# A change to a kernel

A Trainium2 kernel in raw Bass. Each change is traced through the code before it is run; then its result is given, and at the end why.

## The inputs

The reference program's inputs, by name, type and shape:

~~~text
L0_attn_a_x: float32 [8, 256, 128]
L0_attn_a_Mq: float32 [128, 512]
L0_attn_a_Mk: float32 [128, 512]
L0_attn_a_Mv: float32 [128, 128]
L0_attn_b_wq: float32 [128, 128]
L0_attn_b_w_down: float32 [128, 64]
L0_attn_b_wk_up: float32 [64, 128]
L0_attn_b_wv_up: float32 [64, 128]
L0_attn_b_wo: float32 [128, 128]
L0_ffn_w_gate: float32 [128, 8]
L0_ffn_b_gate: float32 [8]
L0_ffn_W1: float32 [8, 128, 512]
L0_ffn_b1: float32 [8, 512]
L0_ffn_W2: float32 [8, 512, 128]
L0_ffn_b2: float32 [8, 128]
~~~

## The kernel

This version passes the check below. Parts that the changes do not touch are left out, as marked.

~~~python
from contextlib import ExitStack
import numpy as np
import concourse.bass as bass
from concourse import mybir
ALU = mybir.AluOpType
ACT = mybir.ActivationFunctionType
AX = mybir.AxisListType
F32 = mybir.dt.float32
BF16 = mybir.dt.bfloat16
I32 = mybir.dt.int32
U32 = mybir.dt.uint32
P = 128
D = 128
B = 8
T = 256
NT = B * T // P
EPS = 1e-5
HA = 8
KA = 64
VA = D // HA
RT = T // HA
SCALE_A = 1.0 / 8.0
NE = 8
# ... lines 24 to 26 left out
REGION = NT * P
# ... lines 28 to 31 left out
HB = 16
DB = D // HB
LAT = 64
# ... lines 35 to 38 left out
class Chain:
    def __init__(self, eng, sem):
        self.eng, self.sem, self.base, self.k = eng, sem, 0, 0
    def inc(self, ins):
        ins.then_inc(self.sem, 1)
        self.k += 1
    def wait(self):
        self.eng.wait_ge(self.sem, self.base + self.k)
    def link(self, ins):
        self.inc(ins)
        self.wait()
    def restart(self, base):
        self.base, self.k = base, 0
def build(nc, x_in, Mq_in, Mk_in, Mv_in, wq_in, wdown_in, wkup_in, wvup_in, wo_in,
          wg_in, bg_in, W1_in, b1_in, W2_in, b2_in, cst_in, sel_in, out, xs_dram):
    with ExitStack() as ctx:
        def sb(name, shape, dt=F32):
            return ctx.enter_context(nc.sbuf_tensor(name, shape, dt))
        def sem(name):
            return ctx.enter_context(nc.semaphore(name))
# ... lines 59 to 63 left out
        def const(name):
# ... lines 65 to 74 left out
        xb = sb("xb", [D, 2, T])
        QT = sb("QT", [P, 2, HA, P])
        keys = sb("keys", [P, 2 * 2 * 4 * HA * RT])
# ... lines 78 to 91 left out
        zeros = sb("zeros", [P, D])
# ... lines 93 to 103 left out
        tiles = sb("tiles", [P, 4, NE])
        both = sb("both", [P, 2])
# ... lines 106 to 116 left out
        row = sb("row", [P, SLOTS], I32)
# ... lines 118 to 123 left out
        token = sb("token", [P, TURN, 1], U32)
        xgT = sb("xgT", [D, 2, P])
        W1s = sb("W1s", [D, 2, MLP])
# ... lines 127 to 133 stand in the diff
        wkv = sb("wkv", [LAT, 2 * D])
        wo = sb("wo", [D, D])
        latT = sb("latT", [LAT, T])
# ... lines 137 to 139 left out
        qs = sb("qs", [P, 2, 2, HB, 64], BF16)
        ks = sb("ks", [P, 2, 2, HB, 64], BF16)
        vst = sb("vst", [P, 2, 2, D])
        Vb = sb("Vb", [P, 2, 2, HB, 32])
        nm = sb("nm", [P, 2, HB])
        nmr = sb("nmr", [P, 2, HB])
        ms = sb("ms", [P, 2, P], BF16)
        mT = sb("mT", [P, 2, P], BF16)
        rsum = sb("rsum", [P, 2, HB])
        OTb = vs[:, :, :, :, :].rearrange("p s h c n -> p (s h c n)").rearrange(
            "p (a q t) -> p a q t", a=2, t=T)
        spare = OT[:, :, :, :, :].rearrange("p h j s i -> p (h j s i)").rearrange("p (k u c) -> p k u c", k=2, u=2)
# ... lines 152 to 158 stand in the diff
        S4 = ctx.enter_context(nc.psum_tensor("S4", [P, 4, 512], F32))
        S = [S4[:, 0:2, :], S4[:, 2:4, :]]
        loaded = sem("loaded")
# ... lines 162 to 173 left out
        a_scores = sem("a_scores")
# ... lines 175 to 183 left out
        for n in range(2):
            ffn.append({k: sem(f"f{n}_{k}") for k in
                        ("logits", "chain", "chain1", "chain2", "exp", "counts", "rank", "totals", "pos",
                         "table", "padded", "scat0", "scat1",
                         "in0", "in1", "xt", "xgT", "w", "h", "hTa", "hTd", "y", "yo",
# ... lines 189 to 195 stand in the diff
        sel_loaded = sem("sel_loaded")
        w_loaded = sem("w_loaded")
        pool_const = sem("pool_const")
# ... lines 199 to 201 left out
        slots_zero = sem("slots_zero")
        named = sem("named")
        flat = nc.dram_tensor("rows", (CHUNKS * P * P,), F32).ap()
# ... lines 205 to 211 stand in the diff
                copies.append((t[:, :, u, :, 48:64], mask))
        copies.append((identb[:, :], ident))
        def own(n, c):
            return n == 3 or (n == 1 and isinstance(c, int) and c >= B - 2)
        def normed(n, c, p):
            if own(n, c):
                return yg[:, 2 * c:2 * c + 2, 0:D]
            return xnb[:, p, :, 0:D]
        def rows_of(n, c, p):
            if own(n, c):
                return yg[:, 2 * c:2 * c + 2, :]
            return xnb[:, p, :, :]
        def waits(eng, s, value):
            if not isinstance(value, int) or value > 0:
                eng.wait_ge(s, value)
        def live(tile):
            return not isinstance(tile, int) or 0 <= tile < SLOTS
        def there(b):
            return not isinstance(b, int) or 0 <= b < B
        def b_rounds(eng, round_):
# ... lines 232 to 236 left out
            for b in range(5, B + 1):
# ... lines 238 to 241 left out
        def b_parts(eng, chain, p, k):
# ... lines 243 to 250 left out
            for i in range(2):
# ... lines 252 to 257 left out
                else:
                    chain.inc(eng.tensor_tensor(part(i, 2), view(rest2, i), part(i, 1), ALU.subtract))
            chain.wait()
        def hidden(par, c):
            return S4[:, 2 * par + c // 2, (c % 2) * P:(c % 2 + 1) * P]
# ... lines 263 to 276 left out
        def ffn_return(eng, n, odd):
# ... lines 278 to 280 left out
            for c in range(odd, B, 2):
                eng.dma_start(yg[:, 2 * c:2 * c + 2, 0:D],
                              y_dram[c * T:(c + 1) * T, :].rearrange("(u p) d -> p u d", p=P)
                              ).then_inc(gathered[c], 16)
        @block.sync
        def _(sp):
            def load_x(g):
                sp.dma_start(x[:, 4 * g:4 * g + 4, :], x_view[:, 4 * g:4 * g + 4, :]).then_inc(x_loaded[g], 16)
            load_x(0)
            sp.dma_start(Mq[:, :], Mq_in).then_inc(loaded, 16)
            load_x(1)
# ... lines 292 to 298 stand in the diff
            sp.dma_start(wkv[:, D:2 * D], wvup_in).then_inc(b_loaded, 16)
            sp.dma_start(wo[:, :], wo_in).then_inc(b_loaded, 16)
            sp.dma_start(wg[:, :], wg_in).then_inc(w_loaded, 16)
            sp.dma_start(bg[:, :], bg_in.unsqueeze(0).to_broadcast([P, NE])).then_inc(w_loaded, 16)
            sp.dma_start(W1[:, :, :], W1_in.rearrange("e d m -> d e m")).then_inc(w_loaded, 16)
            sp.dma_start(W2[:, :, :, :], W2_in.rearrange("e (c p) d -> p e c d", p=P)).then_inc(w_loaded, 16)
            sp.dma_start(b1[:, :, :].rearrange("p e c -> p (e c)"), b1_in.rearrange("e (c p) -> p (e c)", p=P),
                         allow_slow_non_contiguous=True).then_inc(w_loaded, 16)
            sp.dma_start(b2[:, :, :], b2_in.unsqueeze(0).to_broadcast([P, NE, D])).then_inc(w_loaded, 16)
            sp.wait_ge(pool_const, 1)
            sp.dma_start(flat.rearrange("(p k d) -> p k d", p=P, d=D),
                         zeros[:, :].unsqueeze(1).to_broadcast([P, CHUNKS, D])).then_inc(slots_zero, 16)
            def ffn_loads(n):
                f = ffn[n]
                sp.wait_ge(f["scat0"], 16 * NT // 2)
                sp.wait_ge(f["scat1"], 16 * NT // 2)
                sp.wait_ge(f["table"], 1)
                def load(s, par):
                    at = sp.value_load(row[0:1, bass.ds(s, 1)], min_val=0, max_val=ROWS - P)
                    waits(sp, f["xgT"], s - 1)
                    sp.dma_start(xg[:, par, :], rows[bass.ds(at, P), :]).then_inc(f[f"in{par}"], 16)
                load(0, 0)
                load(1, 1)
                with sp.Fori(1, SLOTS // 2) as k:
# ... lines 323 to 325 left out
            for n in range(2):
                ffn_loads(n)
                ffn_return(sp, n, 0)
            for c in range(0, B, 2):
                sp.wait_ge(ffn[1]["x"], 2 * c + 2)
                sp.dma_start(out_view[:, 2 * c:2 * c + 2, :], x[:, 2 * c:2 * c + 2, :]).then_inc(stored, 16)
            sp.wait_ge(stored, 16 * B)
        def evacuate_a(eng, p, i, bank):
            copy = eng.tensor_copy if eng.engine == mybir.EngineType.DVE else eng.copy
            j0 = 4 * bank
            if i == 0:
                src = pb[bank][:, :].rearrange("p (j t) -> p j t", j=4)
# ... lines 338 to 340 left out
            if i == 1:
                src = pb[bank][:, :].rearrange("p (j s i) -> p j s i", j=4, s=4)
                return copy(KH[:, p, :, j0:j0 + 4, :].rearrange("p s j i -> p j s i"), src)
            src = pb[bank][:, 0:HA * 32].rearrange("p (j c d) -> p j c d", j=HA, c=2)
# ... lines 345 to 347 left out
        def _(dve):
# ... lines 349 to 357 left out
            def norm_apply(n, c, p):
                s = norm[n]
                dve.wait_ge(s["rstd"], c + 1)
                if own(n, c):
                    if n == 1:
                        dve.wait_ge(copied, len(copies))
                elif isinstance(c, int) and c < 2:
                    if n > 0:
                        dve.wait_ge(norm[n - 1]["xt"], B)
# ... lines 367 to 379 left out
            def route_logits(n, c, p, bank):
# ... lines 381 to 397 left out
                dve.tensor_tensor(pair[:, :], onehot[:, 0, :], onehot[:, 1, :], ALU.add).then_inc(f["counts"], 1)
# ... lines 399 to 436 left out
            def a_step(b, hp, p, lag, nxt):
                g = b * 4 + hp
                dve.wait_ge(a_scores, g + 1)
# ... lines 440 to 487 left out
            dve.tensor_copy(yg[:, :, D:D + 1], const("tokens").unsqueeze(2)).then_inc(named, 1)
# ... lines 489 to 511 left out
            def ffn_table(n):
                f = ffn[n]
                chain = Chain(dve, f["chain"])
                link = chain.link
# ... lines 516 to 530 left out
                dve.scalar_tensor_tensor(out=row[:, :], in0=const("slots"), scalar=float(P), in1=row_f[:, :],
                                         op0=ALU.mult, op1=ALU.add).then_inc(f["table"], 1)
            def ffn_pads(n):
                f = ffn[n]
                chain = Chain(dve, f["padded"])
                link = chain.link
# ... lines 537 to 551 left out
            def ffn_tiles(n):
                f = ffn[n]
                dve.wait_ge(f["table"], 1)
                def step(s, turn_at, held):
                    par, before, e = turn_at % 2, held, None
                    if live(s - 1) and before is None:
                        before = dve.value_load(expert[0:1, bass.ds(s - 1, 1)], min_val=0, max_val=NE - 1)
                    if live(s):
                        e = dve.value_load(expert[0:1, bass.ds(s, 1)], min_val=0, max_val=NE - 1)
                    if live(s + 1):
                        dve.wait_ge(f["xt"], s + 2)
                        waits(dve, f["h"], s)
# ... lines 564 to 566 left out
                    if live(s):
                        dve.wait_ge(f["h"], s + 1)
                        waits(dve, f["y"], s - 1)
                        for c in range(MC // 2, MC):
                            last = dve.tensor_scalar(hT[:, par, c, :], hidden(par, c),
                                                     b1[:, bass.ds(e, 1), c:c + 1].squeeze(1), 0.0, ALU.add, ALU.max)
                        last.then_inc(f["hTd"], 1)
                    if live(s - 1):
                        dve.wait_ge(f["y"], s)
                        if isinstance(s, int):
                            waits(dve, f[f"out{1 - par}"], 16 * ((s - 1) // 2))
                        else:
                            dve.wait_ge(f[f"out{1 - par}"], (s - 1 - (1 - par)) * 8)
                        dve.tensor_tensor(yo[:, 1 - par, :], pb[2 - par][:, 0:D], b2[:, bass.ds(before, 1), :].squeeze(1),
                                          ALU.add).then_inc(f["yo"], 1)
                    return e
                slot_steps(dve, step, SLOTS)
            def ffn_add(n, c):
                f = ffn[n]
                dve.wait_ge(gathered[c], 16 * n + 16)
                for t in (2 * c, 2 * c + 1):
                    dve.scalar_tensor_tensor(out=x[:, t, :], in0=yg[:, t, 0:D], scalar=route_p[:, 0, t:t + 1],
                                             in1=x[:, t, :], op0=ALU.mult, op1=ALU.add).then_inc(f["x"], 1)
            dve.wait_ge(ffn[0]["chain1"], 6 * B)
# ... lines 591 to 595 left out
            def b_turn(b, i, src, done):
                dve.wait_ge(bs["latT"] if i == 0 else bs["v"], b + 1)
                cos = const("cos").rearrange("p (u d) -> p u d", u=2)
                sin = const("sin").rearrange("p (u r) -> p u r", u=2)
                for u in range(2):
                    v = src(u).rearrange("p (h d) -> p h d", d=DB)
                    o = [turn[:, k, i, u, :].rearrange("p (h d) -> p h d", d=DB) for k in range(2)]
                    c = cos[:, u, :].unsqueeze(1).to_broadcast([P, HB, DB])
                    sn = sin[:, u, 0:DB].unsqueeze(1).to_broadcast([P, HB, DB])
                    dve.tensor_tensor(o[0], v, c, ALU.mult)
# ... lines 606 to 615 stand in the diff
                for t, hi, mid in ((qs, (0, 1), (2, 3)), (ks, (0, 2), (1, 3))):
                    v = t[:, p, :, :, :].rearrange("p u h c -> p (u h) c")
                    dst = v[:, :, 8 * hi[1]:8 * hi[1] + 32].rearrange("p n (m d) -> p n m d", d=8)[:, :, 0:4:3, :]
                    dve.tensor_copy(dst, v[:, :, 0:8].unsqueeze(2).to_broadcast([P, 2 * HB, 2, 8]))
                    last = dve.tensor_copy(v[:, :, 8 * mid[1]:8 * mid[1] + 8], v[:, :, 8 * mid[0]:8 * mid[0] + 8])
                last.then_inc(bs["rep"], 1)
# ... lines 622 to 635 stand in the diff
                dve.reciprocal(rsum[:, u, :], o[:, :, DB]).then_inc(bs["rsum"], 1)
                dve.wait_ge(bs["rsum"], b * 2 + u + 1)
                waits(dve, bs["at"], b)
                dve.tensor_tensor(att[:, u, :].rearrange("p (h d) -> p h d", d=DB), o[:, :, 0:DB],
                                  rsum[:, u, :].unsqueeze(2).to_broadcast([P, HB, DB]), ALU.mult
                                  ).then_inc(bs["att"], 1)
            def b_turn_q(b):
                dve.wait_ge(bs["p1"], b + 1)
                if not isinstance(b, int) or b > 1:
                    dve.wait_ge(bs["split"], b)
                b_turn(b, 0, lambda u: pb[0][:, u * D:(u + 1) * D], bs["turnq"])
            def b_turn_k(b):
                dve.wait_ge(bs["p2"], b + 1)
                b_turn(b, 1, lambda u: pb[0][:, 2 * u * D:(2 * u + 1) * D], bs["turnk"])
            def b_round(b, p):
# ... lines 651 to 654 left out
                        norm_stats(3, c, c)
                b_router(b, 0, (6, 7), router_first)
                if isinstance(b, int) and b == 7:
# ... lines 658 to 664 stand in the diff
                    norm_stats(3, b - 3, (b - 3) % 2)
                if l: b_normal(b - 1, 0)
                if isinstance(b, int) and b == 7:
                    norm_apply(3, 4, 0)
                b_router(b, 0, (5, 6), router_second)
# ... lines 670 to 676 stand in the diff
                if isinstance(b, int) and b == 7:
                    norm_apply(3, 5, 1)
                b_router(b, 1, (7,), router_second)
# ... lines 680 to 685 left out
                if l:
                    dve.wait_ge(bs["at"], b)
                    dve.tensor_copy(attT[:, :, :], pb[1][:, 0:T].rearrange("p (u t) -> p u t", u=2)
# ... lines 689 to 694 left out
                if l:
                    dve.wait_ge(bs["y"], b)
                    xs = x[:, bass.ds((b - 1) * 2, 2), :]
                    dve.tensor_tensor(xs, xs, pb[1][:, 0:T].rearrange("p (u c) -> p u c", u=2), ALU.add
# ... lines 699 to 707 left out
            def b_router(b, point, rounds, what):
                if isinstance(b, int) and b in rounds:
                    what(1, router_at(b, point))
            chain0 = Chain(dve, bs["chain0"])
            for c in range(B + 1):
# ... lines 713 to 719 left out
                if c == 3:
                    b_turn_k(0)
                    dve.wait_ge(bs["turnk"], 1)
# ... lines 723 to 725 left out
            dve.sem_inc(bs["split"], 1)
# ... lines 727 to 732 left out
            dve.wait_ge(ffn[1]["chain1"], 6 * B)
# ... lines 734 to 741 left out
        def _(act):
            def norm_out(n, c, p, bank):
                s = norm[n]
                act.wait_ge(s["xt"], c + 1)
                if n % 2:
                    dst = xnTb[:, p, :, :]
                elif c < 2:
                    dst = xb[:, c, :].rearrange("p (u t) -> p u t", u=2)
                else:
                    dst = xnT[:, 2 * c:2 * c + 2, :]
                act.copy(dst, bank[:, 0:T].rearrange("p (t c) -> p t c", t=2)).then_inc(s["xnT"], 1)
# ... lines 753 to 760 left out
            def a_step(b, hp, p, lag, nxt):
# ... lines 762 to 780 left out
                if isinstance(b, int) and 0 <= 4 * b + hp - 3 < len(copies):
                    if 4 * b + hp == 3:
                        act.wait_ge(ident_loaded, 16)
                        act.wait_ge(sel_loaded, 16)
                    act.copy(*copies[4 * b + hp - 3]).then_inc(copied, 1)
# ... lines 786 to 803 left out
            def ffn_tiles(n):
                f = ffn[n]
                act.wait_ge(f["table"], 1)
                def weights(s, par):
                    e = act.value_load(expert[0:1, bass.ds(s, 1)], min_val=0, max_val=NE - 1)
                    act.copy(W1s[:, par, :], W1[:, bass.ds(e, 1), :].squeeze(1)).then_inc(f["w"], 1)
                weights(0, 0)
                weights(1, 1)
                def step(s, turn_at, held):
                    par = turn_at % 2
                    if live(s):
                        e = act.value_load(expert[0:1, bass.ds(s, 1)], min_val=0, max_val=NE - 1)
                        act.wait_ge(f["h"], s + 1)
                        waits(act, f["y"], s - 1)
# ... lines 818 to 829 left out
            def b_latent(b):
                act.wait_ge(bs["p1"], b + 1)
                waits(act, bs["p2"], b)
                act.copy(latT[:, :], pb[0][0:LAT, T:2 * T]).then_inc(bs["latT"], 1)
            def b_v(b, p):
                act.wait_ge(bs["p2"], b + 1)
                src = pb[0][:, :].rearrange("p (u i h d) -> p u i h d", u=2, i=2, d=DB)
                waits(act, bs["vb"], b - 1)
                act.copy(vst[:, p, :, :].rearrange("p u (h d) -> p u h d", d=DB), src[:, :, 1, :, :]).then_inc(bs["v"], 1)
            def b_qT(b, p, i):
# ... lines 840 to 849 stand in the diff
                act.activation(Eb[:, q % 2, :, :], S4[:, 0:3, :], ACT.Exp, scale=SCALE_B).then_inc(bs["exp"], 1)
            def b_outT(b, p, q):
                act.wait_ge(bs["pv"], b * 4 + q + 1)
                act.copy(OTb[:, p, q, :], pb[1][:, 0:T]).then_inc(bs["ot"], 1)
            def b_round(b, p):
                n, nnn, c, l = there(b + 1), there(b + 3), there(b), there(b - 1)
                if n: b_qT(b + 1, 1 - p, 0)
# ... lines 857 to 870 stand in the diff
                if c: b_outT(b, p, 1)
                if nnn: b_v(b + 3, 1 - p)
                if c: b_outT(b, p, 2)
                if c: b_exp(b, 3)
                b_router(b, 3)
                if n:
                    act.wait_ge(bs["mt"], b + 2)
                    act.copy(mT[:, :, :], pb[2][:, 0:P].bitcast(BF16).rearrange("p (u t) -> p u t", u=2)
                             ).then_inc(bs["mT"], 1)
# ... lines 880 to 883 left out
            for c in range(B):
# ... lines 885 to 888 left out
            norm_out(3, B - 1, 1, pb[2])
# ... lines 890 to 892 left out
            for c in range(1, B, 2):
# ... lines 894 to 896 left out
        def _(pool):
            pool.memset(zeros[:, :], 0.0).then_inc(pool_const, 1)
# ... lines 899 to 903 left out
            def inverse_deviation(n, c, p):
                s = norm[n]
                pool.wait_ge(s["mv"], c + 1)
                pool.tensor_tensor(rstd[:, p, :], mv[:, p, :, 1], consts[:, 0, :], ALU.add).then_inc(s["vareps"], 1)
# ... lines 908 to 919 left out
            pool.memset(Vb[:, :, :, :, :], 0.0).then_inc(bs["const"], 1)
            pool.memset(ms[:, :, :], 0.0).then_inc(bs["const"], 1)
            pool.wait_ge(bs["const"], 2)
            pool.memset(Vb[:, :, :, :, DB:DB + 1], 1.0).then_inc(bs["const"], 1)
            def a_stage(b, p):
                pool.tensor_tensor(xb[:, p, :].rearrange("p (u t) -> p u t", u=2), xnT[:, bass.ds(b * 2, 2), :],
                                   zeros[:, :].unsqueeze(1).to_broadcast([P, 2, P]), ALU.add).then_inc(a_xb, 1)
# ... lines 927 to 933 left out
            def a_batch(b, p, lag, ahead):
                for hp in range(4):
# ... lines 936 to 942 left out
                    if isinstance(b, int) and 4 * b + hp + 5 < B:
# ... lines 944 to 956 left out
            scatter(0, 5, 1)
            inverse_deviation(1, 7, 1)
            scatter(0, 6, 0)
# ... lines 960 to 967 stand in the diff
                    if live(s):
                        pool.wait_ge(f["yo"], s + 1)
                        pool.sem_inc(pool_goes, 1)
# ... lines 971 to 975 left out
            for c in range(B):
                inverse_deviation(2, c, c % 2)
            def b_stage(b, p):
                pool.tensor_tensor(xb[:, p, :].rearrange("p (u t) -> p u t", u=2), xnT[:, bass.ds(b * 2, 2), :],
                                   zeros[:, :].unsqueeze(1).to_broadcast([P, 2, P]), ALU.add).then_inc(bs["xb"], 1)
            def b_split(b, p):
                chain = Chain(pool, bs["chain"])
                chain.restart((b - 1) * 9)
                pool.wait_ge(bs["turnq"], b + 1)
                pool.wait_ge(bs["turnk"], b + 1)
                if isinstance(b, int) and b == 1:
                    pool.wait_ge(bs["split"], 1)
                waits(pool, bs["tk"], b * 2 - 2)
# ... lines 989 to 991 left out
                pool.sem_inc(bs["split"], 1)
            def b_maxima(b):
                chain = Chain(pool, bs["mchain"])
# ... lines 995 to 1006 stand in the diff
                waits(pool, bs["pv"], b * 4 - 4)
                z = zeros[:, :].rearrange("p (h d) -> p h d", d=DB)
                for u in range(2):
                    last = pool.tensor_tensor(Vb[:, p, u, :, 0:DB], vst[:, p, u, :].rearrange("p (h d) -> p h d", d=DB), z,
                                              ALU.add)
                last.then_inc(bs["vb"], 1)
            def b_round(b, p):
# ... lines 1014 to 1022 left out
                if there(b + 4):
                    pool.wait_ge(bs["latT"], b + 3)
# ... lines 1025 to 1040 left out
            pool.wait_ge(norm[2]["xnT"], B)
            pool.wait_ge(bs["latT"], 1)
# ... lines 1043 to 1048 left out
        def _(pe):
            def norm_transpose(n, c, p, bank):
                s = norm[n]
                pe.wait_ge(s["xn"], c + 1)
                if n % 2 == 0 and not (n == 0 and c < 2):
                    waits(pe, s["xnT"], c - (0 if n == 0 and c > 3 else 1))
# ... lines 1055 to 1062 left out
            def ranks(n, c, bank):
                f = ffn[n]
                pe.wait_ge(f["counts"], c + 1)
                waits(pe, f["chain2"], c * 3)
# ... lines 1067 to 1069 left out
            def totals(n):
                f = ffn[n]
                pe.wait_ge(f["chain2"], 3 * B)
# ... lines 1073 to 1083 left out
            def a_project(b, p, i, free):
# ... lines 1085 to 1089 left out
                for bank in range(2 if i < 2 else 1):
# ... lines 1091 to 1094 left out
                    dst = pb[bank]
# ... lines 1096 to 1127 left out
            def a_step(b, hp, p, lag, nxt):
# ... lines 1129 to 1134 left out
                for c in range(2):
                    for h in range(2):
                        rows = slice(64 * h, 64 * h + 64)
# ... lines 1138 to 1140 left out
                last.then_inc(a_scores, 1)
                if nxt and hp < 3:
                    a_project(b + 1, 1 - p, hp, True)
                if hp == 2 and lag:
                    if there(b - 3):
                        pe.wait_ge(ffn[0]["pos"], b - 2)
                    if isinstance(b, int) and b == 1:
                        pe.wait_ge(norm[0]["xnT"], B)
# ... lines 1149 to 1200 left out
            def ffn_tiles(n):
                f = ffn[n]
                pe.wait_ge(f["table"], 1)
                def step(s, turn_at, held):
# ... lines 1205 to 1209 left out
                    def fetch():
# ... lines 1211 to 1214 left out
                        waits(pe, f["xgT"], s + 1)
# ... lines 1216 to 1218 left out
                    if live(s):
                        pe.wait_ge(f["w"], s + 1)
                        pe.wait_ge(f["xgT"], s + 1)
                        waits(pe, f["hTa"], s - 1)
                        waits(pe, f["hTd"], s - 1)
# ... lines 1224 to 1229 left out
                    if live(s - 1):
                        pe.wait_ge(f["hTa"], s)
                        pe.wait_ge(f["hTd"], s)
                        waits(pe, f["yo"], s - 2)
# ... lines 1234 to 1240 left out
            def b_q(b, p):
                if isinstance(b, int) and b < 2:
                    pe.wait_ge(norm[2]["xnT"], b + 1)
                else:
                    pe.wait_ge(bs["xb"], b - 1)
                for u in range(2):
                    pe.matmul(pb[0][:, u * D:(u + 1) * D], xb[:, p, u * P:(u + 1) * P], wq[:, :], start=True, stop=True)
                pe.matmul(pb[0][0:LAT, T:2 * T], wdown[:, :], xb[:, p, :], start=True, stop=True).then_inc(bs["p1"], 1)
            def b_kv(b):
                pe.wait_ge(bs["latT"], b + 1)
                pe.wait_ge(bs["turnq"], b + 1)
                for u in range(2):
                    last = pe.matmul(pb[0][:, 2 * u * D:2 * (u + 1) * D], latT[:, u * P:(u + 1) * P], wkv[:, :],
                                     start=True, stop=True)
                last.then_inc(bs["p2"], 1)
            def b_transpose(src, p, i, done):
                dst = pb[0][:, :].bitcast(BF16)
                for n in range(4):
                    for u in range(2):
                        last = pe.transpose(dst[:, n * T + u * P:n * T + (u + 1) * P],
                                            src[:, p, u, 2 * (4 * i + n):2 * (4 * i + n) + 2, :]
                                            .rearrange("p h c -> p (h c)"), identb[:, :])
                last.then_inc(done, 1)
            def b_tq(b, p, i):
                if i == 0:
                    pe.wait_ge(bs["rep"], b + 1)
                b_transpose(qs, p, i, bs["tq"])
            def b_tk(b, p, i):
                pe.wait_ge(bs["qT"], b * 2 + i + 1)
                b_transpose(ks, p, i, bs["tk"])
            def b_scores(b, p, q):
                if q % 2 == 0:
# ... lines 1273 to 1305 stand in the diff
                    pe.wait_ge(bs["vb"], b + 1)
# ... lines 1307 to 1313 stand in the diff
                last.then_inc(bs["pv"], 1)
            def b_natural(b, p, u):
                if u == 0:
# ... lines 1317 to 1320 left out
            def b_round(b, p):
                n, nn, nnn, c, l = there(b + 1), there(b + 2), there(b + 3), there(b), there(b - 1)
                if n:
                    if nn:
                        pe.wait_ge(bs["turnk"], b + 3)
# ... lines 1326 to 1330 left out
                if l:
                    waits(pe, bs["x"], b - 1)
# ... lines 1333 to 1341 left out
                if n and router_at(b, 0) is not None:
                    pe.wait_ge(norm[3]["xnT"], router_at(b, 0))
                    waits(pe, ffn[1]["pos"], router_at(b, 0) - 1)
# ... lines 1345 to 1349 left out
                if c:
                    waits(pe, bs["att"], b * 2 - 1)
# ... lines 1352 to 1388 left out
                if n:
                    pe.wait_ge(bs["ms"], b + 2)
                    for u in range(2):
                        last = pe.transpose(pb[2][:, 0:P].bitcast(BF16)[:, u * P:(u + 1) * P], ms[:, u, :], identb[:, :])
# ... lines 1393 to 1399 left out
            def router_first(h):
                if h in (1, 2):
                    pe.wait_ge(bs["max"], 12 * (h + 5))
                if h in (1, 2, 3):
                    pe.wait_ge(bs["mT"], h + 5)
                if h == 2:
                    pe.wait_ge(pool_const, 6)
                if there(h - 2):
                    waits(pe, ffn[1]["pos"], h - 2)
                    logits(1, h - 2, h % 2, pb[3])
                if there(h - 1):
                    waits(pe, norm[3]["xnT"], h - 1)
# ... lines 1412 to 1415 left out
            def b_router(b, point, rounds, what):
                if isinstance(b, int) and b in rounds:
                    what(router_at(b, point))
# ... lines 1419 to 1425 stand in the diff
                if c == 0: b_q(0, 0)
                if c == 1: b_kv(0)
                if c == 2:
                    pe.wait_ge(bs["turnk"], 1)
# ... lines 1430 to 1434 left out
            for h in range(B, B + 2):
# ... lines 1436 to 1442 left out
def _constants():
    i = np.arange(P)
    cols = {}
    cols["ident"] = np.eye(P)
    cols["pick"] = np.concatenate([np.eye(P) * ((i // VA) % 2 == jj)[:, None] for jj in range(2)], 1)
    inv = 1.0 / 10000.0 ** (np.arange(0, DB, 2, dtype=np.float32) / DB)
    ang = np.outer(np.arange(T, dtype=np.float32), inv)
    cos, sin = np.repeat(np.cos(ang), 2, 1), np.repeat(np.sin(ang), 2, 1)
    sin[:, 0::2] *= -1
    page = np.arange(T)[:, None] // PAGE
    pages = np.arange(NPG)[None, :]
    zero = np.zeros((T, 8))
    qmask = np.concatenate([np.where(page < pages, MASKED, 0.0), zero], 1)
    kmask = np.concatenate([page == pages, zero], 1)
    for name, c in (("cos", cos), ("sin", sin), ("qmask", qmask), ("kmask", kmask)):
        cols[name] = np.concatenate([c[:P], c[P:]], 1)
    cols["order"] = np.tile(NE - np.arange(NE), (P, 1))
    cols["region"] = np.where(i[:, None] == 0, REGION * np.arange(NE), 0)
    cols["steps"] = np.tile((REGION * np.arange(NE)[:, None] + P * np.arange(NT)).reshape(1, -1), (P, 1))
    cols["slots"] = np.tile(np.arange(SLOTS), (P, 1))
    cols["tokens"] = P * np.arange(NT)[None, :] + np.arange(P)[:, None]
    cols["within"] = P * np.arange(SLOTS)[None, :] + np.arange(P)[:, None]
    cols["padding"] = B * T + cols["within"]
    cols["ones"] = np.ones((P, P))
# ... lines 1467 to 1476 stand in the diff
    NCST += _c.shape[1]
_INS = ["L0_attn_a_x", "L0_attn_a_Mq", "L0_attn_a_Mk", "L0_attn_a_Mv", "L0_attn_b_wq", "L0_attn_b_w_down",
        "L0_attn_b_wk_up", "L0_attn_b_wv_up", "L0_attn_b_wo", "L0_ffn_w_gate", "L0_ffn_b_gate", "L0_ffn_W1",
        "L0_ffn_b1", "L0_ffn_W2", "L0_ffn_b2"]
def kernel(**inputs):
# ... lines 1482 to 1484 left out
    arrays = {f"in_{n}": np.ascontiguousarray(inputs[n]) for n in _INS}
    arrays["in_constants"] = np.concatenate(list(_constants().values()), 1).astype(np.float32)
# ... lines 1487 to 1489 left out
    out = nc.dram_tensor("out_0", (B, T, D), F32, kind="ExternalOutput").ap()
# ... lines 1491 to 1494 left out
~~~

## The check

Each version is built for the chip and then run in the instruction-level simulator with its race detector on. The run must end, and the outputs must be finite and agree with the reference within bounds. A version can fail by a data race, a semaphore race, a deadlock, NaN or inf, wrong values, a read of memory that it has not written, or a refusal by the build. The simulator fills memory that was never written with NaN and refuses most reads of bytes that still belong to an earlier tile.

## Change 1, to the kernel above

~~~diff
--- before.py
+++ after.py
@@ -127,7 +127,7 @@
         hT = sb("hT", [P, 2, MC, P])
         yo = sb("yo", [P, 2, D])
         yg = sb("yg", [P, NT, W])
-        sel = sb("sel", [P, HB, P], BF16)
+        sel = sb("sel", [P, HB // 2, P], BF16)
         identb = sb("identb", [P, P], BF16)
         wq = sb("wq", [D, HB * DB])
         wdown = sb("wdown", [D, LAT])
@@ -152,7 +152,7 @@
         att, attT = spare[:, 0, :, :], spare[:, 1, :, :]
         qT = QT[:, :, :, :].rearrange("p a j t -> p (a j t)").bitcast(BF16).rearrange(
             "p (a n t) -> p a n t", a=2, t=T)
-        kT = keys[:, :].bitcast(BF16).rearrange("p (a n h t) -> p a n h t", a=2, h=2, t=T)
+        kT = keys[:, :].bitcast(BF16)[:, 0:2 * 8 * T].rearrange("p (a n t) -> p a n t", a=2, t=T)
         Eb = E[:, :, :, :, :].rearrange("p s h c q -> p (s h c q)")[:, 0:2 * 3 * 512].rearrange(
             "p (a k c) -> p a k c", a=2, c=512)
         pb = [ctx.enter_context(nc.psum_tensor(f"bank{i}", [P, 512], F32)) for i in range(4)]
@@ -189,7 +189,7 @@
                          "out0", "out1", "x")})
         gathered = [sem(f"gathered{c}") for c in range(B)]
         bs = {k: sem(f"b_{k}") for k in
-              ("const", "chain0", "zero", "xb", "p1", "latT", "turnq", "p2", "turnk", "v", "vb", "chain", "split", "rep", "tq", "qT", "tk",
+              ("const", "chain0", "xb", "p1", "latT", "turnq", "p2", "turnk", "v", "vb", "chain", "split", "rep", "tq", "qT", "tk",
                "kT", "kTa", "s", "max", "mchain", "ms", "mt", "mT", "st", "exp", "pv", "ot", "on", "rsum", "att",
                "at", "attT", "y", "x")}
         b_loaded = sem("b_loaded")
@@ -205,7 +205,7 @@
         rows = flat[0:ROWS * W].rearrange("(r w) -> r w", w=W)
         y_dram = xs_dram
         block = ctx.enter_context(nc.Block())
-        copies = [(sel[:, 4 * k:4 * k + 4, :], yg[:, 4 * k:4 * k + 4, 0:D]) for k in range(4)]
+        copies = [(sel[:, 4 * k:4 * k + 4, :], yg[:, 4 * k:4 * k + 4, 0:D]) for k in range(2)]
         for t, name in ((qs, "qmask"), (ks, "kmask")):
             for u in range(2):
                 mask = const(name)[:, 16 * u:16 * u + 16].unsqueeze(1).unsqueeze(1).to_broadcast([P, 2, HB, 16])
@@ -292,7 +292,7 @@
             sp.dma_start(cst[:, P:NCST], cst_in[:, P:NCST]).then_inc(cst_loaded, 16)
             load_x(2)
             load_x(3)
-            sp.dma_start(yg[:, :, 0:D], sel_in.rearrange("p (h k) -> p h k", h=HB)).then_inc(sel_loaded, 16)
+            sp.dma_start(yg[:, 0:HB // 2, 0:D], sel_in.rearrange("p (n k) -> p n k", n=HB // 2)).then_inc(sel_loaded, 16)
             sp.dma_start(wq[:, :], wq_in).then_inc(b_loaded, 16)
             sp.dma_start(wdown[:, :], wdown_in).then_inc(b_loaded, 16)
             sp.dma_start(wkv[:, 0:D], wkup_in).then_inc(b_loaded, 16)
@@ -606,10 +606,11 @@
                     dve.tensor_tensor(o[1][:, :, 0:DB:2], v[:, :, 1:DB:2], sn[:, :, 0:DB:2], ALU.mult)
                     last = dve.tensor_tensor(o[1][:, :, 1:DB:2], v[:, :, 0:DB:2], sn[:, :, 1:DB:2], ALU.mult)
                 last.then_inc(done, 1)
-            def b_kT(b, p, i):
+            def b_kT(b, p):
+                i = 0
                 dve.wait_ge(bs["tk"], b * 2 + i + 1)
-                src = pb[0][0:64, :].bitcast(BF16).rearrange("p (n t) -> p n t", n=4)
-                dve.tensor_copy(kT[0:64, p, 4 * i:4 * i + 4, 0, :], src).then_inc(bs["kT"], 1)
+                src = pb[0][:, :].bitcast(BF16).rearrange("p (n t) -> p n t", n=4)
+                dve.tensor_copy(kT[:, p, 4 * i:4 * i + 4, :], src).then_inc(bs["kT"], 1)
             def b_repeat(b, p):
                 dve.wait_ge(bs["split"], b + 1)
                 waits(dve, bs["tk"], b * 2 - 2)
@@ -622,14 +623,15 @@
             def b_max(b, q):
                 if q == 0:
                     waits(dve, bs["ms"], b)
-                for d in range(2):
-                    h0 = 4 * q + 2 * d
-                    dve.wait_ge(bs["s"], (b * 4 + q) * 3 + d + 1)
-                    dve.tensor_reduce(nm[:, 1, h0:h0 + 2], pb[2 + d][:, :].rearrange("p (h k) -> p h k", h=2),
+                def late(h):
+                    dve.tensor_reduce(nm[:, 1, 4 * q + h:4 * q + 4:2], pb[2 + h][:, :].rearrange("p (d k) -> p d k", d=2),
                                       AX.X, ALU.max, negate=True).then_inc(bs["max"], 1)
+                dve.wait_ge(bs["s"], (b * 4 + q) * 3 + 1)
+                late(0)
                 dve.wait_ge(bs["s"], (b * 4 + q) * 3 + 3)
                 dve.tensor_reduce(nm[:, 0, 4 * q:4 * q + 4], S4[:, 3, :].rearrange("p (h k) -> p h k", h=4),
                                   AX.X, ALU.max, negate=True).then_inc(bs["max"], 1)
+                late(1)
             def b_normal(b, u):
                 dve.wait_ge(bs["on"], b * 2 + u + 1)
                 o = pb[1][:, :].rearrange("p (h r) -> p h r", r=32)
@@ -658,7 +660,7 @@
                     dve.wait_ge(bs["x"], 6)
                     norm_stats(3, 4, 0)
                     b_router(b, 0, (7,), router_second)
-                if n: b_kT(b + 1, 1 - p, 0)
+                if n: b_kT(b + 1, 1 - p)
                 if isinstance(b, int) and b == 5:
                     norm_apply(3, 0, 0)
                 if isinstance(b, int) and b in (5, 6):
@@ -670,7 +672,6 @@
                 b_router(b, 1, (7,), router_first)
                 if n: b_max(b + 1, 0)
                 if n: b_max(b + 1, 1)
-                if n: b_kT(b + 1, 1 - p, 1)
                 if isinstance(b, int) and b == 7:
                     norm_stats(3, 5, 1)
                 if l: b_normal(b - 1, 1)
@@ -840,10 +841,11 @@
                 act.wait_ge(bs["tq"], b * 2 + i + 1)
                 src = pb[0][:, :].bitcast(BF16).rearrange("p (n t) -> p n t", n=4)
                 act.copy(qT[:, p, 4 * i:4 * i + 4, :], src).then_inc(bs["qT"], 1)
-            def b_kT(b, p, i):
+            def b_kT(b, p):
+                i = 1
                 act.wait_ge(bs["tk"], b * 2 + i + 1)
-                src = pb[0][64:128, :].bitcast(BF16).rearrange("p (n t) -> p n t", n=4)
-                act.copy(kT[64:128, p, 4 * i:4 * i + 4, 1, :], src).then_inc(bs["kTa"], 1)
+                src = pb[0][:, :].bitcast(BF16).rearrange("p (n t) -> p n t", n=4)
+                act.copy(kT[:, p, 4 * i:4 * i + 4, :], src).then_inc(bs["kTa"], 1)
             def b_exp(b, q):
                 act.wait_ge(bs["st"], b * 4 + q + 1)
                 waits(act, bs["pv"], b * 4 + q - 1)
@@ -857,14 +859,13 @@
                 if router_at(b, 0) == 3: b_router(b, 0)
                 if l: b_outT(b - 1, 1 - p, 3)
                 if router_at(b, 0) in (2, 7): b_router(b, 0)
-                if n: b_kT(b + 1, 1 - p, 0)
                 if c: b_exp(b, 0)
                 if router_at(b, 0) == 1: b_router(b, 0)
                 b_router(b, 1)
                 if n: b_qT(b + 1, 1 - p, 1)
                 if c: b_exp(b, 1)
                 if c: b_outT(b, p, 0)
-                if n: b_kT(b + 1, 1 - p, 1)
+                if n: b_kT(b + 1, 1 - p)
                 if c: b_exp(b, 2)
                 b_router(b, 2)
                 if nnn: b_latent(b + 3)
@@ -960,8 +961,6 @@
             scatter(0, 7, 1)
             pool.wait_ge(ffn[0]["table"], 1)
             pool.tensor_tensor(sofar[:, :], const("region"), zeros[:, 0:NE], ALU.add).then_inc(pool_const, 1)
-            pool.wait_ge(a_scores, 4 * B)
-            pool.memset(keys[:, :], 0.0).then_inc(bs["zero"], 1)
             def ffn_tiles(n):
                 f = ffn[n]
                 def step(s, turn_at, held):
@@ -995,12 +994,14 @@
                 chain.restart(b * 4)
                 pool.wait_ge(bs["max"], b * 12 + 12)
                 waits(pool, bs["mt"], b)
-                parts = ms[:, :, 0:3 * HB].rearrange("p u (h k) -> p u h k", k=3)
+                parts = ms[:, :, :].rearrange("p u (h r) -> p u h r", h=2)[:, :, :, 0:3 * HB // 2].rearrange(
+                    "p u h (n k) -> p u h n k", k=3)
+                whole, less = [t[:, :, :].rearrange("p u (n h) -> p u h n", h=2) for t in (nm, nmr)]
                 chain.link(pool.tensor_tensor(
-                    parts[:, :, :, 0], nm[:, :, :], zeros[:, 0:2 * HB].rearrange("p (u h) -> p u h", u=2), ALU.add))
-                chain.inc(pool.tensor_tensor(nmr[:, :, :], nm[:, :, :], parts[:, :, :, 0], ALU.subtract))
-                chain.link(pool.tensor_tensor(parts[:, :, :, 1], nm[:, :, :], parts[:, :, :, 0], ALU.subtract))
-                chain.link(pool.tensor_tensor(parts[:, :, :, 2], nmr[:, :, :], parts[:, :, :, 1], ALU.subtract))
+                    parts[:, :, :, :, 0], whole, zeros[:, 0:2 * HB].rearrange("p (u h n) -> p u h n", u=2, h=2), ALU.add))
+                chain.inc(pool.tensor_tensor(less, whole, parts[:, :, :, :, 0], ALU.subtract))
+                chain.link(pool.tensor_tensor(parts[:, :, :, :, 1], whole, parts[:, :, :, :, 0], ALU.subtract))
+                chain.link(pool.tensor_tensor(parts[:, :, :, :, 2], less, parts[:, :, :, :, 1], ALU.subtract))
                 pool.sem_inc(bs["ms"], 1)
             def b_place_v(b, p):
                 pool.wait_ge(bs["v"], b + 1)
@@ -1273,33 +1274,46 @@
                     pe.wait_ge(bs["qT"], b * 2 + 1 + q // 2)
                     kT_there(b, q // 2)
                 before = (b * 4 + q) * 3 - 2
-                for d in range(2):
-                    n = 2 * q + d
-                    waits(pe, bs["max"], before + d)
-                    pe.matmul(pb[2 + d][:, :], qT[:, p, n, P:T], kT[:, p, n, :, :], start=True, stop=True
-                              ).then_inc(bs["s"], 1)
+                rows = [slice(64 * h, 64 * h + 64) for h in range(2)]
+                def late(d, h):
+                    return pe.matmul(pb[2 + h][:, d * T:(d + 1) * T], qT[rows[h], p, 2 * q + d, P:T],
+                                     kT[rows[h], p, 2 * q + d, :], start=True, stop=True)
+                def early(d, h):
+                    return pe.matmul(S4[:, 3, (2 * d + h) * P:(2 * d + h + 1) * P], qT[rows[h], p, 2 * q + d, 0:P],
+                                     kT[rows[h], p, 2 * q + d, 0:P], start=True, stop=True)
+                waits(pe, bs["max"], before)
+                late(0, 0)
+                waits(pe, bs["max"], before + 1)
+                early(0, 1)
+                early(1, 1)
+                late(1, 0).then_inc(bs["s"], 1)
                 waits(pe, bs["max"], before + 2)
-                for d in range(2):
-                    n = 2 * q + d
-                    last = pe.matmul(S4[:, 3, d * T:(d + 1) * T], qT[:, p, n, 0:P], kT[:, p, n, :, 0:P],
-                                     start=True, stop=True)
-                last.then_inc(bs["s"], 1)
+                late(0, 1)
+                early(0, 0)
+                late(1, 1).then_inc(bs["s"], 1)
+                early(1, 0).then_inc(bs["s"], 1)
             def kT_there(b, i):
-                pe.wait_ge(bs["kT"], b * 2 + i + 1)
-                pe.wait_ge(bs["kTa"], b * 2 + i + 1)
+                pe.wait_ge(bs[("kT", "kTa")[i]], b + 1)
             def b_scoresT(b, p, q):
                 if q == 0:
                     pe.wait_ge(bs["mT"], b + 1)
                 waits(pe, bs["exp"], b * 4 + q)
-                for d in range(2):
-                    for h in range(2):
-                        n, hh = 2 * q + d, 4 * q + 2 * d + h
-                        dst = S4[:, d, h * T:(h + 1) * T]
-                        pe.matmul(dst, kT[:, p, n, h, 0:P], qT[:, p, n, :], start=True, stop=False)
-                        pe.matmul(dst, sel[:, hh, :], mT[:, :, :], start=False, stop=True)
-                        dst = S4[:, 2, (2 * d + h) * P:(2 * d + h + 1) * P]
-                        pe.matmul(dst, kT[:, p, n, h, P:T], qT[:, p, n, P:T], start=True, stop=False)
-                        last = pe.matmul(dst, sel[:, hh, :], mT[:, 1, :], start=False, stop=True)
+                rows = [slice(64 * h, 64 * h + 64) for h in range(2)]
+                def early(d, h, add):
+                    n, dst = 2 * q + d, S4[:, h, d * T:(d + 1) * T]
+                    if add:
+                        return pe.matmul(dst, sel[rows[h], n, :], mT[rows[h], :, :], start=False, stop=True)
+                    return pe.matmul(dst, kT[rows[h], p, n, 0:P], qT[rows[h], p, n, :], start=True, stop=False)
+                def late(d, h, add):
+                    n, dst = 2 * q + d, S4[:, 2, (2 * d + h) * P:(2 * d + h + 1) * P]
+                    if add:
+                        return pe.matmul(dst, sel[rows[h], n, :], mT[rows[h], 1, :], start=False, stop=True)
+                    return pe.matmul(dst, kT[rows[h], p, n, P:T], qT[rows[h], p, n, P:T], start=True, stop=False)
+                for d, a, z in ((0, 0, 1), (1, 1, 0)):
+                    steps = ((early, a, False), (late, z, False), (late, z, True), (early, a, True),
+                             (early, z, False), (late, a, False), (early, z, True), (late, a, True))
+                    for what, h, add in steps:
+                        last = what(d, h, add)
                 last.then_inc(bs["st"], 1)
             def b_values(b, p, q):
                 if q == 0:
@@ -1307,7 +1321,7 @@
                 pe.wait_ge(bs["exp"], b * 4 + q + 1)
                 for h in range(4):
                     pe.matmul(pb[1][32 * h:32 * h + 32, 0:T], Vb[:, p, 0, 4 * q + h, :],
-                              Eb[:, q % 2, h // 2, (h % 2) * T:(h % 2 + 1) * T], start=True, stop=False)
+                              Eb[:, q % 2, h % 2, (h // 2) * T:(h // 2 + 1) * T], start=True, stop=False)
                 for h in range(4):
                     last = pe.matmul(pb[1][32 * h:32 * h + 32, P:T], Vb[:, p, 1, 4 * q + h, :],
                                      Eb[:, q % 2, 2, h * P:(h + 1) * P], start=False, stop=True)
@@ -1419,7 +1433,6 @@
             pe.wait_ge(b_loaded, 80)
             pe.wait_ge(bs["const"], 3)
             pe.wait_ge(copied, len(copies))
-            pe.wait_ge(bs["zero"], 1)
             for c in range(B):
                 norm_transpose(2, c, c % 2, pb[2 + c % 2])
                 keep_busy(2, 3)
@@ -1467,10 +1480,11 @@
     cols["before"] = np.triu(np.ones((P, P)), 1)
     return cols
 def _select():
-    s = np.zeros((P, HB, P), np.float32)
-    for h in range(HB):
-        s[3 * h:3 * h + 3, h, :] = 1.0
-    return s.reshape(P, HB * P)
+    s = np.zeros((P, HB // 2, P), np.float32)
+    for n in range(HB // 2):
+        for h in range(2):
+            s[64 * h + 3 * n:64 * h + 3 * n + 3, n, :] = 1.0
+    return s.reshape(P, HB // 2 * P)
 CST, NCST = {}, 0
 for _name, _c in _constants().items():
     CST[_name] = (NCST, NCST + _c.shape[1])
~~~

### Trace

1. Hunks in order.
 - `sel` goes from 16 to 8 blocks of 128 BF16.
 - `kT` loses its `h` axis and becomes [P, 2, 8, 256] BF16 over part of `keys`.
 - Semaphore `zero` is dropped.
 - `copies` has two `sel` entries instead of four.
 - The `sel_in` load fills `yg[:, 0:8, 0:D]`.
 - DVE `b_kT` takes only i = 0, all 128 partitions, one `kT` increment per b.
 - `b_max` reads pb[2], then S4 bank 3, then pb[3], with strided `nm` outputs.
 - In the DVE round, one `b_kT` call replaces two.
 - ACT `b_kT` takes only i = 1 and `kTa`; its round keeps one call.
 - Pool loses a wait on `a_scores` and the memset of `keys`.
 - `b_maxima` lays parts of `ms` out as (h, n, k).
 - PE `b_scores` and `b_scoresT` use 64-row operands in a new order; `kT_there` waits for one of `kT` and `kTa`.
 - `b_values` reads `Eb` with swapped indices.
 - PE drops its wait on `zero`.
 - `_select` is rebuilt as P x 8 x P.

2. `sel`, load and copies. k = 0, 1 give blocks 0:4 and 4:8, so all of `sel` is written from `yg` blocks 0:8, which the DMA fills; `sel_loaded` still reaches 16. Waits on `copied` use `len(copies)`, so they shrink with the list. Blocks 8 to 15 of `yg` are no longer preloaded; the printed `norm_apply` branch uses `own` tiles 12 to 15 as a destination, and `gathered` fills the rest. The host array has 8*128 columns, matching `n=HB // 2`. How `sel_in` gets its shape is left out.

3. `kT` bounds. `keys` holds 2*2*4*8*32 = 4096 F32, which is 8192 BF16. The view takes 2*8*256 = 4096 of them and splits into a=2, n=8, t=256. The source `pb[0]` is 512 F32, or 1024 BF16, n=4 by 256, matching `kT[:, p, 4 * i:4 * i + 4, :]`. DVE fills n 0..3 and ACT fills n 4..7, on all partitions. Is anything now read without the memset? The zeros were needed where the other head's rows lay in each block. Every read now names `rows[h]`, n and t inside the copied block, so every byte read is written.

4. Was the removed Pool block also an ordering edge? It kept `keys` from being overwritten before the A scores had read it. Now the first write is `b_kT`, after `dve.wait_ge(bs["tk"], b * 2 + i + 1)` or the ACT twin. `tk` comes from PE transposes issued after all `a_step` matmuls, and the Trainium skill (TensorE page) says matmuls start and complete in program order. PE had waited for the earlier writers of the A data before reading it. Pool's later B work still begins behind `pool.wait_ge(norm[2]["xnT"], B)`. No printed line waits on `zero` any more, and `pool_const` counts are untouched, since the memset incremented `zero`.

5. Semaphores `kT` and `kTa`. Each rises once per b. `kT_there(b, i)` waits for `kT` or `kTa` at b + 1: for b = 0, 1; for b = 7, 8. `b_scores` q = 0 asks i = 0 and uses n = 0..3 over q = 0, 1; q = 2 asks i = 1 and uses n = 4..7. `b_scoresT` for that b comes after both. The pb[0] image of i = 0 is now read by DVE alone and that of i = 1 by ACT alone, so one wait also covers reuse of pb[0]. Other PE calls stand in lines left out. The rewrite of `kT[p]` for b+1 waits on a transpose issued after the last `scoresT` of b-1.

6. Can the shorter rounds deadlock? DVE drops its i = 1 wait and ACT its i = 0 wait; the remaining ACT call stands where its i = 1 call stood, after `b_outT(b, p, 0)`. On `tk`, `kT` and `kTa`, DVE, ACT and PE wait for less than before, at the same places.

7. Score counts. For group g = b*4+q, `before` = 3g-2. `late(0,0)` on pb[2] waits for 3g-2, bank 3 for 3g-1, pb[3] for 3g. `b_max` increments in exactly that order: `late(0)`, S4[3], `late(1)`. For g = 0 all three values are at most 0 and are skipped. For g = 5 they are 13, 14, 15, and group 4 ended at 15. For g = 31 they are 91, 92, 93. `s` rises on `late(1,0)`, `late(1,1)` and `early(1,0)`; DVE waits 3g+1 before pb[2] and 3g+3 before bank 3 and pb[3]. Twelve `max` increments per b match `b * 12 + 12`.

8. Row tiles in one bank. The Trainium skill (PSUM page) says different row tiles writing one bank and quadrant together collide. `b_scores`, as row half/bank: 0/pb2, 1/S3, 1/S3, 0/pb2, 1/pb3, 0/S3, 1/pb3, 0/S3. Does `early(0,0)` in S3 meet `early(1,1)`? Half 0 must first stream the 256 columns of `late(1,0)`, issued after `early(1,1)`, and `late(0,1)` holds half 1 by then. The 128 columns of `early(1,1)` are past. The next group's S3 write waits for `max`, so the group boundary is safe too.

9. `b_scoresT`, d = 0: 0/S0 (256), 1/S2 (128), 1/S2 (128), 0/S0 (256), 1/S1 (256), 0/S2 (128), 1/S1 (256), 0/S2 (128). Half 1 is in S2 for columns 0 to 256, while half 0 reaches S2 at about 512. For d = 1, half 1 begins S1 again after its own S1, and half 0 follows its own S2 with S2; later half 0 leaves S2 a 256-column matmul before half 1 enters. Each handover has that margin.

10. Accumulation flags. A `start=True` clears the whole bank's bits on the quadrants its output writes, here all 128 partitions. S2 order for d = 0 is `late(0,1)` start and stop, then `late(0,0)` start and stop; S0 and S1 likewise close each group before the next opens. No open group is cleared. The final `late` carries `st`; program-order completion covers the other half's `early`.

11. Values. The transpose puts head 2n+h on rows 64h. `nm` slice `4q+h:4q+4:2` takes heads 4q+h and 4q+h+2, which are d = 0, 1 in pb[2+h]. `ms` splits 128 into h=2, r=64, keeps 24 = 8*3, so a part sits at row 64h+3n+k after transposition; `_select` sets rows 64h+3n..+3 of block n. `whole` maps head 2n+h to (h, n). The rest of `ms` stays zero from its memset. `Eb` bank h%2, offset (h//2)*T, equals S4[h, d*T]; bank 2 keeps (2d+h)*P = h*P.

12. Operands. `zeros[:, 0:32]` splits 2*2*8. `whole` needs three free dims (u, h, n) with steps 16, 1, 2, within the 3-D `tensor_tensor` pattern the Trainium skill gives. Pool still touches SBUF only. The 64-row operands start at 0 or 64 on both sides, legal tile starts. `mchain` still counts four per b.

13. Nothing followed through to a failure. The riskiest new access is S4 bank 2 written from both row halves; it closes on `steps`, which puts an `early` of each half between the two halves' `late` pairs. What remains open is unprinted callers of `b_kT` and `kT_there`. The forecast is a pass.

Verdict before the run: it passes the check (chance of passing: 86 in 100).

### Result

The version failed with a data race.

~~~text
PsumBankConflict: PSUM bank conflict (core 0): PE WRITE(S4) and the earlier PE WRITE(S4) both use PSUM bank 7, partitions 0-31, and nothing orders them: the earlier instruction is PE instruction #1563 and engine PE is only synchronized with PE instructions through #1560. PSUM collision: two Tensor Engine matmuls from different row tiles (stationary operands at SBUF partitions 64 and 0, tiling mode 64x128) write the same PSUM bank quadrant (partitions 0-127 and 0-127) without ordering. The PE array runs different row tiles of one tiling mode concurrently; on trn2 this is NRT error 1004 (PSUM_COLLISION) at 4 or more fp32 columns per matmul and silently wrong sums at 1-2 columns.
Prior Instruction I-7372 :  PE Matmult out=[dt.float32@S4_set+1920:[[2048, 128], [1, 128]]] in=[dt.bfloat16@keys_set+524544:[[8192, 64], [1, 128]], dt.bfloat16@QT_set+262400:[[4096, 64], [1, 128]]] start_tensor_calc=True stop_tensor_calc=True tile_size=(64, 128) tile_position=(64, 0) 
Current Instruction I-7375 :  PE Matmult out=[dt.float32@S4_set+1536:[[2048, 128], [1, 128]]] in=[dt.bfloat16@keys_set:[[8192, 64], [1, 128]], dt.bfloat16@QT_set:[[4096, 64], [1, 128]]] start_tensor_calc=True stop_tensor_calc=True tile_size=(64, 128) tile_position=(0, 0) 
~~~

## Trying a fix

The message names two PE writes of bank 7, which is `S4[:, 3, :]`. Offset 1920 is 1536 + 3 * 128, so the earlier one, #1563, is `early(1, 1)` on rows 64 to 127. Offset 1536 is `early(0, 0)` on rows 0 to 63. PE is ordered only through #1560. The new order in `b_scores` puts no wait on this group's work between them, and steps 8 and 9 count streamed columns instead, which orders nothing across row tiles. One repair is to make PE wait for completion. `late(1, 0)` follows `early(1, 1)` and raises `s` to 3g + 1, so a wait on that value before `early(0, 0)` suffices. `b_scoresT` has the same slip twice per group in `S4[:, 2, :]`; there a semaphore of its own leaves the counts of `st` alone.

~~~diff
--- before.py
+++ after.py
@@ -190,5 +190,5 @@
         gathered = [sem(f"gathered{c}") for c in range(B)]
         bs = {k: sem(f"b_{k}") for k in
-              ("const", "chain0", "xb", "p1", "latT", "turnq", "p2", "turnk", "v", "vb", "chain", "split", "rep", "tq", "qT", "tk",
+              ("const", "chain0", "rows", "xb", "p1", "latT", "turnq", "p2", "turnk", "v", "vb", "chain", "split", "rep", "tq", "qT", "tk",
                "kT", "kTa", "s", "max", "mchain", "ms", "mt", "mT", "st", "exp", "pv", "ot", "on", "rsum", "att",
                "at", "attT", "y", "x")}
@@ -1290,4 +1290,5 @@
                 waits(pe, bs["max"], before + 2)
                 late(0, 1)
+                pe.wait_ge(bs["s"], (b * 4 + q) * 3 + 1)
                 early(0, 0)
                 late(1, 1).then_inc(bs["s"], 1)
@@ -1313,6 +1314,10 @@
                     steps = ((early, a, False), (late, z, False), (late, z, True), (early, a, True),
                              (early, z, False), (late, a, False), (early, z, True), (late, a, True))
-                    for what, h, add in steps:
+                    for k, (what, h, add) in enumerate(steps):
+                        if k == 5:
+                            pe.wait_ge(bs["rows"], (b * 4 + q) * 2 + d + 1)
                         last = what(d, h, add)
+                        if k == 2:
+                            last.then_inc(bs["rows"], 1)
                 last.then_inc(bs["st"], 1)
             def b_values(b, p, q):
~~~

Each change of row half inside S4 bank 3 or bank 2 now stands behind a completed increment of the same group. The waits name only earlier PE matmuls, so they cannot close a cycle. `rows` rises twice per group, matching `(b * 4 + q) * 2 + d + 1`, and takes the place of the dropped `zero`, so the semaphore total equals the passing version's. The remaining risk is a second fault in the changed reads, layouts or left-out callers, which this race would have hidden. Chance of passing: 82 in 100.

The patched version passed the check.

The run confirms that the printed program is free of this race and reaches correct outputs; it was not run on a chip. The patch cures the fault. The `b_scoresT` waits were not tested alone. The forecast's "a completed increment of the same group" is false for one change: bank 3's return to half 1 stands behind the preceding group's `max` increment, 3g - 1.

## Why change 1 failed

The deciding rule, on the Trainium skill's PSUM page, is that different row tiles may not access one bank at the same time, and software must synchronize them. Full-height operands such as `qT[:, p, n, 0:P]` kept one row tile before the change. Chip harm is unclear: the TensorE page has matmuls starting and ending in program order, and `early(0, 0)` queues behind `late(1, 0)` on the same rows, so an actual overlap is not established.

The trace in hindsight. Step 8 is where the trace went wrong. It cited the rule and found the exact pair, then closed with "The 128 columns of `early(1,1)` are past". A column count is not an order between two row tiles. The one printed wait between the calls, `waits(pe, bs["max"], before + 2)`, is skipped in the first group and otherwise names the group before.

Step 9 repeats the error for `S4[:, 2, ...]`; "Each handover has that margin" is timing only. The checker would likely have stopped there next (not run); the patched version puts a wait on `rows` at both handovers. Step 13 rests on the same interleaving.

Step 8's group-boundary claim holds: `before + 1` equals 3g - 1, the previous group's bank-3 increment.

To carry over. When a change splits matmul operands into row tiles of one tiling mode, list for each PSUM bank and 32-partition quadrant the row tiles that write it, and require a wait that covers the earlier write, or an explicit drain, between different tiles; intervening matmuls and column counts do not satisfy the checker.
